# A change to a kernel

A Trainium2 kernel in raw Bass. Each change is traced through the code before it is run; then its result is given, and at the end why.

## The inputs

From the reference program:

~~~python
kernel_name = 'mk_dlrm_tower_d1_rec_r8_0c36bf'
~~~

The reference program's inputs, by name, type and shape:

~~~text
dense_ctx: float32 [2048, 16]
ids: int32 [2048, 16]
tbl_0: float32 [12500, 16]
tbl_1: float32 [1250, 16]
tbl_2: float32 [1000, 16]
tbl_3: float32 [1250, 16]
tbl_4: float32 [12500, 16]
tbl_5: float32 [125000, 16]
tbl_6: float32 [125000, 16]
tbl_7: float32 [125000, 16]
tbl_8: float32 [1250, 16]
tbl_9: float32 [1000, 16]
tbl_10: float32 [12500, 16]
tbl_11: float32 [1000, 16]
tbl_12: float32 [1250, 16]
tbl_13: float32 [12500, 16]
tbl_14: float32 [1250, 16]
tbl_15: float32 [1250, 16]
r_x0: float32 [2048, 39, 16]
W_top1: float32 [272, 512]
b_top1: float32 [512]
W_top2: float32 [512, 256]
b_top2: float32 [256]
W_top3: float32 [256, 1]
L0_rec_w: float32 [16, 16, 16]
L0_rec_alpha: float32 [624, 16]
L0_rec_hv: float32 [16, 16, 1]
~~~

## The kernel

This version passes the check below.

~~~python
from contextlib import ExitStack
import numpy as np
import concourse.bass as bass
from concourse import mybir
F32 = mybir.dt.float32
F32R = mybir.dt.float32r
F16 = mybir.dt.float16
BF16 = mybir.dt.bfloat16
I32 = mybir.dt.int32
ALU = mybir.AluOpType
ACT = mybir.ActivationFunctionType
AX_X = mybir.AxisListType.X
P = 128
VOCAB = [12500, 1250, 1000, 1250, 12500, 125000, 125000, 125000, 1250, 1000, 12500, 1000, 1250, 12500, 1250, 1250]
B, F, H, D, K = 2048, 39, 16, 16, 16
S = len(VOCAB)
E = S * D
REP = F
BLOCK = S * D
J = 8
ONE_HOT = [2, 9, 11, 1, 3, 8, 12]
ONE_HOT_LATE = ONE_HOT[:6]
GATHERED = [s for s in range(S) if s not in ONE_HOT_LATE]
RC = 125
CHUNKS = [VOCAB[s] // RC for s in ONE_HOT]
CHUNK0 = [sum(CHUNKS[:n]) for n in range(len(ONE_HOT))]
NCHUNK = sum(CHUNKS)
NCHUNK_LATE = sum(CHUNKS[:len(ONE_HOT_LATE)])
PARTS = 3
TILES = B // P
HALF = B // 2
HT = HALF // P
GB = 256
TPG = GB // P
SLOTS = 8
GROUPS = B // GB
STAGES = 3
HP = H // 2
F8 = -(-F // 8)
FM = 32
MC = J // 2
NC = MC + 1
EXW = MC * P + P
XLP = (NC + 1) // 2
N1, N2 = 512, 256
DC = 16
def first_value(f):
    return BLOCK * f // REP
def spread_runs():
    runs = []
    for lo, hi in ((0, FM), (FM, F)):
        for odd in (0, 1):
            fs = list(range(lo + odd, hi, 2))
            while fs:
                n = 1
                while n < len(fs) and first_value(fs[n]) == first_value(fs[0]) + 13 * n:
                    n += 1
                n -= n > 1 and first_value(fs[n - 1]) + J > E
                width = min(J, E - first_value(fs[0]))
                runs.append((fs[0], n, first_value(fs[0]), width))
                fs = fs[n:]
    return runs
RUNS = spread_runs()
NSMALL, NSMALL_LATE = len(ONE_HOT), len(ONE_HOT_LATE)
LOOKUPS = [(n, c) for n in range(NSMALL) for c in range(CHUNKS[n])]
SPLIT_FIRST = CHUNK0[3]
TAKE_AT = 5
SUM_AT, OPERANDS_AT, BLAST_AT, COEF_AT = 7, 10, 14, 17
DENSE_AT = 45
LATE_FIRST = 14
LATE_STEPS = 11
def late_lookups(step):
    if step < 0:
        return range(LATE_FIRST)
    if step >= LATE_STEPS:
        return range(0)
    return range(LATE_FIRST + (NCHUNK_LATE - LATE_FIRST) * step // LATE_STEPS,
                 LATE_FIRST + (NCHUNK_LATE - LATE_FIRST) * (step + 1) // LATE_STEPS)
def gathered_tables(g):
    return [s for s in GATHERED if g >= GROUPS // 2 or s not in ONE_HOT]
def gathered_by(g):
    return sum(16 * TPG * len(gathered_tables(n)) for n in range(g % 2, g + 1, 2))
def shape_constants():
    e = np.arange(F * BLOCK).reshape(F, D, D)
    first = np.array([first_value(f) for f in range(F)])[:, None, None, None]
    slot = (e[:, :, None, :] // REP) == first + np.arange(J)[None, None, :, None]
    slot_mask = np.zeros((F8 * 8, D, P), np.float32)
    slot_mask[0:F] = slot.reshape(F, D, P)
    slot_mask = slot_mask.reshape(F8, P, P).transpose(1, 0, 2).reshape(P, F8 * P)
    slot_block = (np.arange(P)[:, None] // D == np.arange(J)[None]).astype(np.float32)
    rows = np.arange(P)
    half = np.stack([rows // FM % 2 == 0, rows // FM % 2 == 1, rows // 64 == 0, rows // 64 == 1], 1)
    table_row = np.concatenate([np.arange(P)[:, None] * c + np.arange(c) for c in CHUNKS], 1)
    return slot_mask, np.concatenate([slot_block, half, table_row], 1).astype(np.float32)
def dlrm_tower(nc, ids, ids_t, small_tables, tables, x0_g, dense_t, alpha, w_hv, w1z, w1d, w2, b2, w3,
               slot_mask, masks, y):
    with ExitStack() as ctx:
        def sb(name, shape, dt=F32):
            return ctx.enter_context(nc.sbuf_tensor(name, shape, dt))
        def sem(name):
            return ctx.enter_context(nc.semaphore(name))
        ident = sb("ident", [P, P])
        ids_sb = sb("ids_sb", [P, TILES, S], I32)
        e_all = sb("e_all", [P, TILES * E])
        spread = sb("spread", [P, 2, TPG, EXW])
        xl = sb("xl", [P, 2, NC, GB])
        x0_main = sb("x0_main", [P, 2, HP, GB])
        x0_last = sb("x0_last", [P, 2, HP, GB])
        prod = sb("prod", [P, NC, HP, GB])
        coef = sb("coef", [P, NC, HP, 2 * K])
        z_sb = sb("z_sb", [P, 2, 2, GB])
        h1_sb = sb("h1_sb", [P, N1 // P, GB])
        h2_sb = sb("h2_sb", [P, N2 // P, GB])
        y_sb = sb("y_sb", [P, GROUPS, GB // 4])
        dense_sb = sb("dense_sb", [P, B], F32R)
        w1z_sb = sb("w1z_sb", [P, 2, N1])
        w1d_sb = sb("w1d_sb", [P, N1], F32R)
        w2_sb = sb("w2_sb", [P, N1 // P, N2])
        b2_sb = sb("b2_sb", [P, N2 // P])
        w3_sb = sb("w3_sb", [P, N2 // P])
        masks_sb = sb("masks_sb", [P, J + 4 + NCHUNK])
        block_sb, half_sb, row_sb = masks_sb[:, 0:J], masks_sb[:, J:J + 4], masks_sb[0:RC, J + 4:J + 4 + NCHUNK]
        parts = sb("parts", [RC, NCHUNK, PARTS, D], BF16)
        ids_h = sb("ids_h", [RC, NSMALL, B], F16)
        onehot = sb("onehot", [RC, SLOTS, HALF], BF16)
        alpha_sb = sb("alpha_sb", [P, F8, K])
        w_hv_sb = sb("w_hv_sb", [P, K * H + K])
        wh_sb = sb("wh_sb", [P, K, H])
        bsum_sb = sb("bsum_sb", [P, F + 1, K])
        arena = prod[:, :, :, :].rearrange("p c h b -> p (c h b)")
        at = [0]
        def early(n):
            at[0] += n
            assert at[0] <= NC * HP * GB
            return arena[:, at[0] - n:at[0]]
        mask_sb = early(F8 * P)
        alpha_block = early(F8 * 8 * K).rearrange("p (c f k) -> p c f k", c=F8, f=8)
        wblock = early(K * J * H).rearrange("p (k j h) -> p k j h", k=K, j=J)
        blast = early(K * 2 * 8 * J).rearrange("p (k h f j) -> p k h f j", k=K, h=2, j=J)
        table_sb = early(NCHUNK * D)[0:RC, :].rearrange("p (c d) -> p c d", d=D)
        rest_sb = early((NCHUNK - SPLIT_FIRST) * D)[0:RC, :].rearrange("p (c d) -> p c d", d=D)
        ids_i = early(STAGES * HALF)[0:RC, :].bitcast(I32).rearrange("p (a b) -> p a b", a=STAGES)
        dense_f = [spread[:, a, :, :].rearrange("p t c -> p (t c)")[:, 0:HALF] for a in range(2)]
        w1d_f = z_sb[:, 0, :, :].rearrange("p a b -> p (a b)")
        bank = [ctx.enter_context(nc.psum_tensor(f"bank{i}", [P, 512], F32)) for i in range(8)]
        z_ps = bank[0:2]
        t_ps = bank[2:4]
        h1_ps = bank[4:6]
        h2_ps = h1_ps[1]
        y_ps = h1_ps[0]
        look_ps = bank[6:8]
        b_ps, c_ps, c4_ps = bank[0:2], bank[2], bank[3]
        prep_in = sem("prep_in")
        masks_in = sem("masks_in")
        coef_in = sem("coef_in")
        table_in = sem("table_in")
        mlp_in = sem("mlp_in")
        pads_done = sem("pads_done")
        dense_in = sem("dense_in")
        dense_zeroed = sem("dense_zeroed")
        dense_high = sem("dense_high")
        dense_low = sem("dense_low")
        ident_done = sem("ident_done")
        ids_in = sem("ids_in")
        staged = [sem(f"staged{i}") for i in range(STAGES)]
        ids_ready = sem("ids_ready")
        wh_done = sem("wh_done")
        alpha_spread = sem("alpha_spread")
        bsum_done = sem("bsum_done")
        bsum_copied = sem("bsum_copied")
        lhs_done = sem("lhs_done")
        c_done = sem("c_done")
        coef_done = sem("coef_done")
        split_step = sem("split_step")
        onehot_ready = sem("onehot_ready")
        onehot_used = sem("onehot_used")
        looked_up = sem("looked_up")
        gathered = [sem(f"gathered{i}") for i in range(2)]
        x0_in = [sem(f"x0_in{i}") for i in range(2)]
        spread_ready = sem("spread_ready")
        transposed = sem("transposed")
        xl_ready = sem("xl_ready")
        product_ready = sem("product_ready")
        contracted = sem("contracted")
        z_ready = sem("z_ready")
        h1_summed = sem("h1_summed")
        h1_ready = sem("h1_ready")
        h2_summed = sem("h2_summed")
        h2_ready = sem("h2_ready")
        y_summed = sem("y_summed")
        y_ready = sem("y_ready")
        stored = sem("stored")
        PREP_LOADS, MLP_LOADS, X0_LOADS, DENSE_LOADS = 2, 4, 4, 12
        block = ctx.enter_context(nc.Block())
        @block.sync
        def _(sp):
            sp.dma_start(table_sb, small_tables.rearrange("p (c d) -> p c d", d=D)).then_inc(table_in, 16)
            sp.dma_start(masks_sb[:, :], masks).then_inc(masks_in, 16)
            sp.dma_start(alpha_sb[:, :, :], alpha.rearrange("(c p) k -> p c k", p=P)).then_inc(prep_in, 16)
            sp.dma_start(mask_sb, slot_mask).then_inc(prep_in, 16)
            sp.dma_start(w_hv_sb[:, :], w_hv.unsqueeze(0).broadcast_to([J, D, K * H + K])).then_inc(coef_in, 16)
            sp.wait_ge(dense_zeroed, 3)
            for q in range(4):
                rows = slice(32 * q, 32 * q + DC + 1)
                for a in range(2):
                    sp.dma_start(dense_f[a][rows, :], dense_t[:, a * HALF:(a + 1) * HALF]).then_inc(dense_in, 16)
                sp.dma_start(w1d_f[rows, :], w1d).then_inc(dense_in, 16)
            def load_x0(g, p):
                if g >= 2:
                    sp.wait_ge(product_ready, NC * (g - 1))
                mine = x0_g[g:g + 1]
                for j in range(2):
                    sp.dma_start(x0_main[64 * j:64 * j + 2 * FM, p, :, :],
                                 mine[0, :, 0:FM, :]).then_inc(x0_in[p], 16)
                for odd in range(2):
                    sp.dma_start(x0_last[64 * odd:64 * odd + 64, p, :, :],
                                 mine[0, odd, FM:FM + 8, :].unsqueeze(1).broadcast_to(
                                     [8, J, HP * GB])).then_inc(x0_in[p], 16)
            load_x0(0, 0)
            load_x0(1, 1)
            sp.dma_start(w1z_sb[:, :, :], w1z.rearrange("(a p) n -> p a n", p=P)).then_inc(mlp_in, 16)
            sp.dma_start(w2_sb[:, :, :], w2.rearrange("(a p) n -> p a n", p=P)).then_inc(mlp_in, 16)
            sp.dma_start(w3_sb[:, :], w3.rearrange("(a p) n -> p (a n)", p=P),
                         allow_slow_non_contiguous=True).then_inc(mlp_in, 16)
            for g in range(2, GROUPS):
                load_x0(g, g % 2)
            sp.wait_ge(y_ready, GROUPS)
            sp.dma_start(y.rearrange("(g q b) a -> q g (b a)", g=GROUPS, q=4), y_sb[0:97:32, :, :]).then_inc(stored, 16)
            sp.wait_ge(stored, 16)
        @block.gpsimd
        def _(pool):
            pool.dma_start(ids_sb[:, :, :], ids.rearrange("(t p) s -> p t s", p=P)).then_inc(ids_in, 16)
            pool.memset(ident[:, :], 0.0).then_inc(ident_done, 1)
            pool.wait_ge(ident_done, 1)
            pool.affine_select(out=ident[:, :], in_=ident[:, :], compare_op=ALU.not_equal, fill=1.0, base=0,
                               pattern=[[-1, P]], channel_multiplier=1).then_inc(ident_done, 1)
            pool.wait_ge(ids_in, 16)
            for g in range(GROUPS):
                if g >= 2:
                    pool.wait_ge(gathered[g % 2], gathered_by(g - 2))
                for t in range(g * TPG, (g + 1) * TPG):
                    for s in gathered_tables(g):
                        pool.indirect_dma_start(
                            out=e_all[:, t * E + s * D:t * E + (s + 1) * D], out_offset=None,
                            in_=tables[s], in_offset=bass.IndirectOffsetOnAxis(ap=ids_sb[:, t, s:s + 1], axis=0),
                        ).then_inc(gathered[g % 2], 16)
        @block.scalar
        def _(act):
            def stage_ids(i):
                n, a = i % NSMALL, i // NSMALL
                act.dma_start(ids_i[:, i % STAGES, :], ids_t[n:n + 1, a * HALF:(a + 1) * HALF].broadcast_to(
                    [RC, HALF])).then_inc(staged[i % STAGES], 16)
            def cast_ids(i):
                n, a = i % NSMALL, i // NSMALL
                act.wait_ge(staged[i % STAGES], 16 * (i // STAGES + 1))
                act.activation(ids_h[:, n, a * HALF:(a + 1) * HALF], ids_i[:, i % STAGES, :], ACT.Copy).then_inc(ids_ready, 1)
                if i + STAGES < NSMALL + NSMALL_LATE:
                    act.wait_ge(ids_ready, i + 1)
                    stage_ids(i + STAGES)
            for i in range(STAGES):
                stage_ids(i)
            act.dma_start(b2_sb[:, :], b2.rearrange("(a p) -> p a", p=P), allow_slow_non_contiguous=True).then_inc(mlp_in, 16)
            for i in range(NSMALL):
                cast_ids(i)
            act.wait_ge(dense_in, 16 * DENSE_LOADS)
            for a in range(2):
                act.activation(dense_sb[:, a * HALF:(a + 1) * HALF], dense_f[a], ACT.Copy).then_inc(dense_high, 1)
            act.activation(w1d_sb[:, :], w1d_f, ACT.Copy).then_inc(dense_high, 1)
            for i in range(NSMALL, NSMALL + NSMALL_LATE):
                cast_ids(i)
            def spread_group(g, p):
                act.wait_ge(gathered[p], gathered_by(g))
                act.wait_ge(looked_up, NSMALL if g < GROUPS // 2 else NSMALL + NSMALL_LATE)
                last = None
                for f0, count, i0, width in RUNS:
                    for odd in range(2):
                        src = window(g, i0, count, width)
                        if f0 < FM:
                            dst = spread[:, p, :, 0:MC * P].rearrange("p t (j h f) -> p t j h f", j=J, h=2)[
                                :, :, 0:width, odd, f0:f0 + 2 * count - 1:2]
                        else:
                            dst = spread[:, p, :, MC * P:EXW].rearrange("p t (h f j) -> p t h f j", h=2, f=8)[
                                :, :, odd, f0 - FM:f0 - FM + 2 * count - 1:2, 0:width].rearrange("p t f j -> p t j f")
                        last = act.activation(dst, src, ACT.Copy)
                last.then_inc(spread_ready, 1)
            def window(g, i0, count, width):
                first = e_all[:, g * TPG * E + i0:g * TPG * E + i0 + 1]
                return bass.AP(first.tensor, first.offset, [list(first.ap[0]), [E, TPG], [1, width], [13, count]])
            def copy_xl(g, p):
                for i in range(XLP):
                    act.wait_ge(transposed, XLP * g + (i + 1))
                    n = min(2, NC - 2 * i)
                    act.activation(xl[:, p, 2 * i:2 * i + n, :],
                                   t_ps[(p + i) % 2][:, 0:n * GB].rearrange("p (a b) -> p a b", a=n),
                                   ACT.Copy).then_inc(xl_ready, 1)
            def relu1(m):
                for i in range(2):
                    act.wait_ge(h1_summed, 2 * m + (i + 1))
                    act.activation(h1_sb[:, 2 * i:2 * i + 2, :],
                                   h1_ps[i][:, :].rearrange("p (a b) -> p a b", a=2), ACT.Relu).then_inc(h1_ready, 1)
            def relu2(m):
                act.wait_ge(h2_summed, m + 1)
                for a in range(2):
                    act.activation(h2_sb[:, a, :], h2_ps[:, a * GB:(a + 1) * GB], ACT.Relu,
                                   bias=b2_sb[:, a:a + 1]).then_inc(h2_ready, 1)
            def copy_y(m):
                act.wait_ge(y_summed, m + 1)
                act.activation(y_sb[:, m, :], y_ps[:, 0:GB // 4], ACT.Copy).then_inc(y_ready, 1)
            def copy_z(g, p):
                act.wait_ge(contracted, NC * (g + 1))
                act.activation(z_sb[:, p, :, :], z_ps[p][:, :].rearrange("p (a b) -> p a b", a=2),
                               ACT.Copy).then_inc(z_ready, 1)
            act.wait_ge(pads_done, 1)
            act.wait_ge(mlp_in, 16 * MLP_LOADS)
            spread_group(0, 0)
            copy_xl(0, 0)
            spread_group(1, 1)
            for g in range(GROUPS):
                p = g % 2
                if g < GROUPS - 1:
                    copy_xl(g + 1, 1 - p)
                if g > 0:
                    relu1(g - 1)
                if g < GROUPS - 2:
                    spread_group(g + 2, p)
                if g > 0:
                    relu2(g - 1)
                    copy_y(g - 1)
                copy_z(g, p)
            relu1(GROUPS - 1)
            relu2(GROUPS - 1)
            copy_y(GROUPS - 1)
        @block.vector
        def _(dve):
            for a in range(2):
                dve.memset(dense_f[a], 0.0).then_inc(dense_zeroed, 1)
            dve.memset(w1d_f, 0.0).then_inc(dense_zeroed, 1)
            def split_dense():
                dve.wait_ge(dense_high, 3)
                for a in range(2):
                    cols = slice(a * HALF, (a + 1) * HALF)
                    dve.tensor_tensor(dense_sb[64:P, cols], dense_f[a][64:P, :], dense_sb[64:P, cols],
                                      ALU.subtract).then_inc(dense_low, 1)
                for q in (32, 96):
                    dve.tensor_tensor(w1d_sb[q:q + 32, :], w1d_f[q:q + 32, :], w1d_sb[q:q + 32, :],
                                      ALU.subtract).then_inc(dense_low, 1)
                dve.wait_ge(dense_low, 4)
                pads = spread[:, :, :, MC * P:EXW].rearrange("p a t (h c) -> p (a t) h c", h=2)
                dve.memset(pads[:, :, :, (F - FM) * J - 1:64], 0.0).then_inc(pads_done, 1)
            def split_tables(part, chunks):
                rows = table_sb[:, chunks, :]
                rest = rest_sb[:, 0:chunks.stop - chunks.start, :]
                dve.tensor_copy(parts[:, chunks, 0, :], rows).then_inc(split_step, 1)
                dve.wait_ge(split_step, 4 * part + 1)
                dve.tensor_tensor(rest, rows, parts[:, chunks, 0, :], ALU.subtract).then_inc(split_step, 1)
                dve.wait_ge(split_step, 4 * part + 2)
                dve.tensor_copy(parts[:, chunks, 1, :], rest).then_inc(split_step, 1)
                dve.wait_ge(split_step, 4 * part + 3)
                dve.tensor_tensor(parts[:, chunks, 2, :], rest, parts[:, chunks, 1, :], ALU.subtract).then_inc(split_step, 1)
            def spread_alpha():
                dve.wait_ge(prep_in, 16 * PREP_LOADS)
                dve.tensor_tensor(alpha_block, alpha_sb[:, :, :].unsqueeze(2).broadcast_to([P, F8, 8, K]),
                                  block_sb.unsqueeze(1).unsqueeze(3).broadcast_to([P, F8, 8, K]),
                                  ALU.mult).then_inc(alpha_spread, 1)
            def coef_operands():
                dve.wait_ge(coef_in, 16)
                dve.tensor_tensor(wh_sb[:, :, :], w_hv_sb[:, 0:K * H].rearrange("p (k h) -> p k h", k=K),
                                  w_hv_sb[:, K * H:].unsqueeze(2).broadcast_to([P, K, H]), ALU.mult).then_inc(wh_done, 1)
                dve.wait_ge(wh_done, 1)
                dve.tensor_tensor(wblock, wh_sb[:, :, :].unsqueeze(2).broadcast_to([P, K, J, H]),
                                  block_sb.unsqueeze(1).unsqueeze(3).broadcast_to([P, K, J, H]),
                                  ALU.mult).then_inc(lhs_done, 1)
            def spread_sums():
                dve.wait_ge(bsum_done, 1)
                dve.tensor_copy(bsum_sb[:, 0:FM, :],
                                b_ps[0][:, :].rearrange("p (f k) -> p f k", k=K)).then_inc(bsum_copied, 1)
                dve.tensor_copy(bsum_sb[:, FM:FM + 8, :],
                                b_ps[1][:, 0:8 * K].rearrange("p (f k) -> p f k", k=K)).then_inc(bsum_copied, 1)
                dve.wait_ge(bsum_copied, 2)
                for h in range(2):
                    dve.tensor_tensor(
                        blast[:, :, h, :, :], bsum_sb[:, FM:FM + 8, :].rearrange("p f k -> p k f").unsqueeze(3).broadcast_to([P, K, 8, J]),
                        block_sb.unsqueeze(1).unsqueeze(2).broadcast_to([P, K, 8, J]), ALU.mult).then_inc(lhs_done, 1)
            def copy_coef():
                dve.wait_ge(c_done, 1)
                for h in range(2):
                    dve.tensor_scalar(
                        coef[:, 0:MC, :, h * K:(h + 1) * K].rearrange("p c a k -> p (c a) k"),
                        c_ps[:, :].rearrange("p (k c) -> p c k", k=K), half_sb[:, h:h + 1], None,
                        ALU.mult).then_inc(coef_done, 1)
                    dve.tensor_scalar(
                        coef[:, MC, :, h * K:(h + 1) * K],
                        c4_ps[:, 0:K * H].rearrange("p (k a h) -> p h a k", k=K, h=2)[:, h], half_sb[:, 2 + h:3 + h], None,
                        ALU.mult).then_inc(coef_done, 1)
            def make_onehot(a, i):
                n, c = LOOKUPS[i]
                at = a * NCHUNK + i
                if at >= SLOTS:
                    dve.wait_ge(onehot_used, at - SLOTS + 1)
                if c == 0:
                    dve.wait_ge(ids_ready, a * NSMALL + n + 1)
                dve.tensor_scalar(onehot[:, at % SLOTS, :], ids_h[:, n, a * HALF:(a + 1) * HALF],
                                  row_sb[:, i:i + 1], None, ALU.is_equal).then_inc(onehot_ready, 1)
            def take_rows(a, n):
                dve.wait_ge(onehot_used, a * NCHUNK + CHUNK0[n] + CHUNKS[n])
                s = ONE_HOT[n]
                dve.tensor_reduce(
                    e_all[:, :].rearrange("p (t i) -> p t i", i=E)[:, a * HT:(a + 1) * HT, s * D:(s + 1) * D],
                    look_ps[(a * NSMALL + n) % 2][:, 0:HT * PARTS * D].rearrange("p (t c d) -> p t d c", t=HT, c=PARTS),
                    AX_X, ALU.add).then_inc(looked_up, 1)
            def lookup_step(a, i):
                make_onehot(a, i)
                n, c = LOOKUPS[i]
                if n > 0 and c == TAKE_AT:
                    take_rows(a, n - 1)
            dve.wait_ge(table_in, 16)
            split_tables(0, slice(0, SPLIT_FIRST))
            dve.wait_ge(masks_in, 16)
            for i in range(NCHUNK):
                lookup_step(0, i)
                if i == 3:
                    dve.wait_ge(split_step, 4)
                    split_tables(1, slice(SPLIT_FIRST, NCHUNK))
                if i == SUM_AT:
                    spread_alpha()
                if i == OPERANDS_AT:
                    coef_operands()
                if i == BLAST_AT:
                    spread_sums()
                if i == DENSE_AT:
                    split_dense()
            take_rows(0, NSMALL - 1)
            copy_coef()
            for i in late_lookups(-1):
                lookup_step(1, i)
            for g in range(GROUPS):
                p = g % 2
                dve.wait_ge(x0_in[p], 16 * X0_LOADS * (g // 2 + 1))
                for c in range(NC):
                    dve.wait_ge(xl_ready, XLP * g + (c // 2 + 1))
                    if g > 0:
                        dve.wait_ge(contracted, NC * (g - 1) + (c + 1))
                    x0 = x0_main if c < MC else x0_last
                    dve.tensor_tensor(prod[:, c, :, :], x0[:, p, :, :],
                                      xl[:, p, c, :].unsqueeze(1).broadcast_to([P, HP, GB]),
                                      ALU.mult).then_inc(product_ready, 1)
                    if NC * g + c > 0:
                        for i in late_lookups(NC * g + c - 1):
                            lookup_step(1, i)
                    if NC * g + c == LATE_STEPS:
                        take_rows(1, NSMALL_LATE - 1)
        @block.tensor
        def _(pe):
            def sum_alpha():
                pe.wait_ge(prep_in, 16 * PREP_LOADS)
                pe.wait_ge(alpha_spread, 1)
                for c in range(F8):
                    last = pe.matmul(b_ps[c // 4][:, c % 4 * P:(c % 4 + 1) * P], mask_sb[:, c * P:(c + 1) * P],
                                     alpha_block[:, c, :, :].rearrange("p f k -> p (f k)"), start=True, stop=True)
                last.then_inc(bsum_done, 1)
            def make_coef(k):
                if k == 0:
                    pe.wait_ge(bsum_copied, 2)
                    pe.wait_ge(lhs_done, 3)
                for j in range(2):
                    for odd in range(2):
                        row = 64 * j + 32 * odd
                        pe.matmul(c_ps[row:row + FM, k * MC * HP:(k + 1) * MC * HP], bsum_sb[:, 0:FM, k],
                                  wblock[:, k, j::2, odd::2], start=True, stop=True)
                last = pe.matmul(c4_ps[:, k * H:(k + 1) * H], blast[:, k, :, :, :].rearrange("p h f j -> p (h f j)"),
                                 wh_sb[:, k, :], start=True, stop=True)
                if k == K - 1:
                    last.then_inc(c_done, 1)
            def look_up(a, i):
                n, c = LOOKUPS[i]
                at = a * NCHUNK + i
                turn = a * NSMALL + n
                if c == 0 and turn >= 2:
                    pe.wait_ge(looked_up, turn - 1)
                pe.wait_ge(onehot_ready, at + 1)
                for t in range(HT):
                    last = pe.matmul(look_ps[turn % 2][:, t * PARTS * D:(t + 1) * PARTS * D],
                                     onehot[:, at % SLOTS, t * P:(t + 1) * P],
                                     parts[:, i, :, :].rearrange("p c d -> p (c d)"),
                                     start=(c == 0 and t == 0), stop=(c == CHUNKS[n] - 1), skip_group_check=True)
                last.then_inc(onehot_used, 1)
            pe.wait_ge(split_step, 4)
            made = 0
            for i in range(NCHUNK):
                if i == SPLIT_FIRST:
                    pe.wait_ge(split_step, 8)
                look_up(0, i)
                if i == SUM_AT:
                    sum_alpha()
                while made < K and i >= COEF_AT + made * (NCHUNK - 1 - COEF_AT) // (K - 1):
                    make_coef(made)
                    made += 1
            def transpose_values(g, p):
                pe.wait_ge(spread_ready, g + 1)
                for i in range(XLP):
                    if g > 0 or i >= 2:
                        pe.wait_ge(xl_ready, XLP * g + (i - 1))
                    for c in range(2 * i, min(2 * i + 2, NC)):
                        for t in range(TPG):
                            col = c % 2 * GB + t * P
                            last = pe.transpose(t_ps[(p + i) % 2][:, col:col + P],
                                                spread[:, p, t, c * P:(c + 1) * P], ident[:, :])
                    last.then_inc(transposed, 1)
            def contract(g, p, c):
                pe.wait_ge(product_ready, NC * g + (c + 1))
                for a in range(2):
                    for q in range(4):
                        last = pe.matmul(z_ps[p][32 * q:32 * q + 32, a * GB:(a + 1) * GB], coef[:, c, 4 * a + q, :],
                                         prod[:, c, 4 * a + q, :], start=(c == 0 and a == 0), stop=(c == NC - 1),
                                         skip_group_check=True)
                last.then_inc(contracted, 1)
            def layer1(m, p, i):
                if m > 0 and i == 0:
                    pe.wait_ge(y_ready, m)
                for a in range(2):
                    out = h1_ps[i][:, a * GB:(a + 1) * GB]
                    cols = slice((2 * i + a) * P, (2 * i + a + 1) * P)
                    pe.matmul(out, w1d_sb[:, cols], dense_sb[:, m * GB:(m + 1) * GB], start=True, stop=False)
                    pe.matmul(out, w1z_sb[:, 0, cols], z_sb[:, p, 0, :], start=False, stop=False)
                    last = pe.matmul(out, w1z_sb[:, 1, cols], z_sb[:, p, 1, :], start=False, stop=True)
                last.then_inc(h1_summed, 1)
            def layer2(m):
                pe.wait_ge(h1_ready, 2 * m + 2)
                for a in range(2):
                    for c in range(N1 // P):
                        last = pe.matmul(h2_ps[:, a * GB:(a + 1) * GB], w2_sb[:, c, a * P:(a + 1) * P],
                                         h1_sb[:, c, :], start=(c == 0), stop=(c == N1 // P - 1))
                last.then_inc(h2_summed, 1)
            def layer3(m):
                pe.wait_ge(h2_ready, 2 * m + 2)
                for a in range(2):
                    for q in range(4):
                        last = pe.matmul(y_ps[32 * q:32 * q + 1, 0:GB // 4], w3_sb[:, a:a + 1],
                                         h2_sb[:, a, q * (GB // 4):(q + 1) * (GB // 4)], start=(a == 0), stop=(a == 1))
                last.then_inc(y_summed, 1)
            for i in late_lookups(-1):
                look_up(1, i)
            pe.wait_ge(ident_done, 2)
            pe.wait_ge(coef_done, 4)
            pe.wait_ge(mlp_in, 16 * (MLP_LOADS))
            pe.wait_ge(dense_low, 4)
            transpose_values(0, 0)
            for g in range(GROUPS):
                p = g % 2
                if g < GROUPS - 1:
                    transpose_values(g + 1, 1 - p)
                for c in range(NC):
                    contract(g, p, c)
                    if g > 0 and c == 0:
                        pe.wait_ge(z_ready, g)
                    if g > 0 and c < 2:
                        layer1(g - 1, 1 - p, c)
                    if g > 0 and c == 3:
                        layer2(g - 1)
                    for i in late_lookups(NC * g + c):
                        look_up(1, i)
                if g > 0:
                    layer3(g - 1)
            pe.wait_ge(z_ready, GROUPS)
            m, p = GROUPS - 1, (GROUPS - 1) % 2
            layer1(m, p, 0)
            layer1(m, p, 1)
            layer2(m)
            layer3(m)
def kernel(dense_ctx, ids, r_x0, W_top1, b_top1, W_top2, b_top2, W_top3, L0_rec_w, L0_rec_alpha, L0_rec_hv, **tables):
    import numpy as _np
    import concourse.bacc as _bacc
    from concourse import mybir as _mybir
    from concourse.bass_utils import run_bass_kernel_spmd as _run
    flat = lambda a: _np.ascontiguousarray(_np.asarray(a))
    ids, w1, hv = flat(ids), flat(W_top1), flat(L0_rec_hv)
    slot_mask, masks = shape_constants()
    x0 = _np.zeros((B, FM + 8, H), _np.float32)
    x0[:, 0:F] = flat(r_x0)
    arrays = {
        "ids": ids,
        "ids_t": flat(ids[:, ONE_HOT].T),
        **{f"tbl_{s}": flat(tables[f"tbl_{s}"]) for s in GATHERED},
        "x0_g": flat(x0.reshape(GROUPS, GB, FM + 8, HP, 2).transpose(0, 4, 2, 3, 1).reshape(GROUPS, 2, FM + 8, HP * GB)),
        "small_tables": _np.concatenate([flat(tables[f"tbl_{s}"]).reshape(RC, -1) for s in ONE_HOT], 1),
        "dense_t": _np.concatenate([flat(dense_ctx).T, _np.ones((1, B), _np.float32)], 0),
        "alpha": _np.concatenate([flat(L0_rec_alpha), _np.zeros(((8 * F8 - F) * S, K), _np.float32)], 0),
        "w_hv": _np.concatenate([flat(L0_rec_w).transpose(2, 0, 1).reshape(D, K * H), hv[:, :, 0].T], 1),
        "w1z": flat(w1[:K * H].reshape(K, H, N1).transpose(1, 0, 2).reshape(K * H, N1)),
        "w1d": _np.concatenate([w1[K * H:], flat(b_top1)[None]], 0),
        "w2": flat(W_top2),
        "b2": flat(b_top2),
        "w3": flat(W_top3),
        "slot_mask": slot_mask,
        "masks": masks,
    }
    nc = _bacc.Bacc("TRN2", target_bir_lowering=False, num_devices=1)
    aps = {n: nc.dram_tensor(n, a.shape, _mybir.dt.from_np(a.dtype), kind="ExternalInput").ap() for n, a in arrays.items()}
    table_aps = {s: aps.pop(f"tbl_{s}") for s in GATHERED}
    y = nc.dram_tensor("y", (B, 1), _mybir.dt.float32, kind="ExternalOutput").ap()
    dlrm_tower(nc, tables=table_aps, y=y, **aps)
    return _run(nc, [arrays], core_ids=[0]).results[0]["y"]
~~~

## The check

Each version is built for the chip and then run in the instruction-level simulator with its race detector on. The run must end, and the outputs must be finite and agree with the reference within bounds. A version can fail by a data race, a semaphore race, a deadlock, NaN or inf, wrong values, a read of memory that it has not written, or a refusal by the build. The simulator fills memory that was never written with NaN and refuses most reads of bytes that still belong to an earlier tile.

## Change 1, to the kernel above

~~~diff
--- before.py
+++ after.py
@@ -67,6 +67,10 @@
 TAKE_AT = 5
 SUM_AT, OPERANDS_AT, BLAST_AT, COEF_AT = 7, 10, 14, 17
 DENSE_AT = 45
+SPLIT_FROM = 2
+Z_LOW_AT, H1_LOW_AT = 1, (2, 3)
+LAYER1_AT, LAYER2_AT = (1, 2), 3
+TRANSPOSES_AT = 1
 LATE_FIRST = 14
 LATE_STEPS = 11
 def late_lookups(step):
@@ -121,7 +125,6 @@
         masks_sb = sb("masks_sb", [P, J + 4 + NCHUNK])
         block_sb, half_sb, row_sb = masks_sb[:, 0:J], masks_sb[:, J:J + 4], masks_sb[0:RC, J + 4:J + 4 + NCHUNK]
         parts = sb("parts", [RC, NCHUNK, PARTS, D], BF16)
-        ids_h = sb("ids_h", [RC, NSMALL, B], F16)
         onehot = sb("onehot", [RC, SLOTS, HALF], BF16)
         alpha_sb = sb("alpha_sb", [P, F8, K])
         w_hv_sb = sb("w_hv_sb", [P, K * H + K])
@@ -142,13 +145,22 @@
         ids_i = early(STAGES * HALF)[0:RC, :].bitcast(I32).rearrange("p (a b) -> p a b", a=STAGES)
         dense_f = [spread[:, a, :, :].rearrange("p t c -> p (t c)")[:, 0:HALF] for a in range(2)]
         w1d_f = z_sb[:, 0, :, :].rearrange("p a b -> p (a b)")
+        with nc.sbuf_tensor("ids_h", [RC, NSMALL, B], F16) as ids_h:
+            pass
+        splits = sb("splits", [P, NSMALL * B // 2], F32R)
+        w1z_parts = splits[:, 0:4 * N1].rearrange("p (i a n) -> p i a n", i=2, a=2)
+        w2_parts = splits[:, 4 * N1:8 * N1].rearrange("p (i a n) -> p i a n", i=2, a=N1 // P)
+        z_high, z_low = [splits[:, n * N1:(n + 1) * N1].rearrange("p (a b) -> p a b", a=2) for n in (8, 9)]
+        h1_high, h1_low = [splits[:, n * N1:(n + 2) * N1].rearrange("p (a b) -> p a b", a=N1 // P) for n in (10, 12)]
         bank = [ctx.enter_context(nc.psum_tensor(f"bank{i}", [P, 512], F32)) for i in range(8)]
         z_ps = bank[0:2]
         t_ps = bank[2:4]
         h1_ps = bank[4:6]
-        h2_ps = h1_ps[1]
-        y_ps = h1_ps[0]
         look_ps = bank[6:8]
+        def h2_ps(m):
+            return h1_ps[1] if m < SPLIT_FROM else look_ps[0]
+        def y_ps(m):
+            return h1_ps[0] if m < SPLIT_FROM else look_ps[1]
         b_ps, c_ps, c4_ps = bank[0:2], bank[2], bank[3]
         prep_in = sem("prep_in")
         masks_in = sem("masks_in")
@@ -183,6 +195,10 @@
         product_ready = sem("product_ready")
         contracted = sem("contracted")
         z_ready = sem("z_ready")
+        weights_high = sem("weights_high")
+        weights_low = sem("weights_low")
+        z_low_ready = sem("z_low_ready")
+        h1_low_ready = sem("h1_low_ready")
         h1_summed = sem("h1_summed")
         h1_ready = sem("h1_ready")
         h2_summed = sem("h2_summed")
@@ -293,23 +309,28 @@
                     act.activation(xl[:, p, 2 * i:2 * i + n, :],
                                    t_ps[(p + i) % 2][:, 0:n * GB].rearrange("p (a b) -> p a b", a=n),
                                    ACT.Copy).then_inc(xl_ready, 1)
-            def relu1(m):
-                for i in range(2):
-                    act.wait_ge(h1_summed, 2 * m + (i + 1))
-                    act.activation(h1_sb[:, 2 * i:2 * i + 2, :],
-                                   h1_ps[i][:, :].rearrange("p (a b) -> p a b", a=2), ACT.Relu).then_inc(h1_ready, 1)
+            def relu1(m, i):
+                act.wait_ge(h1_summed, 2 * m + (i + 1))
+                out = h1_sb[:, :, :] if m < SPLIT_FROM else h1_high
+                act.activation(out[:, 2 * i:2 * i + 2, :],
+                               h1_ps[i][:, :].rearrange("p (a b) -> p a b", a=2), ACT.Relu).then_inc(h1_ready, 1)
             def relu2(m):
                 act.wait_ge(h2_summed, m + 1)
                 for a in range(2):
-                    act.activation(h2_sb[:, a, :], h2_ps[:, a * GB:(a + 1) * GB], ACT.Relu,
+                    act.activation(h2_sb[:, a, :], h2_ps(m)[:, a * GB:(a + 1) * GB], ACT.Relu,
                                    bias=b2_sb[:, a:a + 1]).then_inc(h2_ready, 1)
             def copy_y(m):
                 act.wait_ge(y_summed, m + 1)
-                act.activation(y_sb[:, m, :], y_ps[:, 0:GB // 4], ACT.Copy).then_inc(y_ready, 1)
+                act.activation(y_sb[:, m, :], y_ps(m)[:, 0:GB // 4], ACT.Copy).then_inc(y_ready, 1)
             def copy_z(g, p):
                 act.wait_ge(contracted, NC * (g + 1))
-                act.activation(z_sb[:, p, :, :], z_ps[p][:, :].rearrange("p (a b) -> p a b", a=2),
+                out = z_sb[:, p, :, :] if g < SPLIT_FROM else z_high
+                act.activation(out, z_ps[p][:, :].rearrange("p (a b) -> p a b", a=2),
                                ACT.Copy).then_inc(z_ready, 1)
+            def round_weights():
+                act.wait_ge(onehot_ready, NCHUNK + NCHUNK_LATE)
+                act.activation(w1z_parts[:, 0, :, :], w1z_sb[:, :, :], ACT.Copy).then_inc(weights_high, 1)
+                act.activation(w2_parts[:, 0, :, :], w2_sb[:, :, :], ACT.Copy).then_inc(weights_high, 1)
             act.wait_ge(pads_done, 1)
             act.wait_ge(mlp_in, 16 * MLP_LOADS)
             spread_group(0, 0)
@@ -317,17 +338,22 @@
             spread_group(1, 1)
             for g in range(GROUPS):
                 p = g % 2
-                if g < GROUPS - 1:
-                    copy_xl(g + 1, 1 - p)
-                if g > 0:
-                    relu1(g - 1)
-                if g < GROUPS - 2:
-                    spread_group(g + 2, p)
+                for c in range(NC):
+                    if g < GROUPS - 1 and c == TRANSPOSES_AT:
+                        copy_xl(g + 1, 1 - p)
+                    for i in range(2):
+                        if g > 0 and c == LAYER1_AT[i]:
+                            relu1(g - 1, i)
                 if g > 0:
                     relu2(g - 1)
                     copy_y(g - 1)
+                if g == SPLIT_FROM:
+                    round_weights()
                 copy_z(g, p)
-            relu1(GROUPS - 1)
+                if g < GROUPS - 2:
+                    spread_group(g + 2, p)
+            for i in range(2):
+                relu1(GROUPS - 1, i)
             relu2(GROUPS - 1)
             copy_y(GROUPS - 1)
         @block.vector
@@ -413,6 +439,19 @@
                 n, c = LOOKUPS[i]
                 if n > 0 and c == TAKE_AT:
                     take_rows(a, n - 1)
+            def split_weights():
+                dve.wait_ge(weights_high, 2)
+                for parts_of, weights in ((w1z_parts, w1z_sb), (w2_parts, w2_sb)):
+                    dve.tensor_tensor(parts_of[:, 1, :, :], weights[:, :, :], parts_of[:, 0, :, :],
+                                      ALU.subtract).then_inc(weights_low, 1)
+            def make_z_low(m, p):
+                dve.wait_ge(z_ready, m + 1)
+                dve.tensor_tensor(z_low, z_ps[p][:, :].rearrange("p (a b) -> p a b", a=2), z_high,
+                                  ALU.subtract).then_inc(z_low_ready, 1)
+            def make_h1_low(m, i):
+                dve.wait_ge(h1_ready, 2 * m + (i + 1))
+                dve.scalar_tensor_tensor(h1_low[:, 2 * i:2 * i + 2, :], h1_ps[i][:, :].rearrange("p (a b) -> p a b", a=2), 0.0,
+                                         h1_high[:, 2 * i:2 * i + 2, :], ALU.max, ALU.subtract).then_inc(h1_low_ready, 1)
             dve.wait_ge(table_in, 16)
             split_tables(0, slice(0, SPLIT_FIRST))
             dve.wait_ge(masks_in, 16)
@@ -449,6 +488,17 @@
                             lookup_step(1, i)
                     if NC * g + c == LATE_STEPS:
                         take_rows(1, NSMALL_LATE - 1)
+                    if g == SPLIT_FROM + 1 and c == 0:
+                        split_weights()
+                    if g > SPLIT_FROM and c == Z_LOW_AT:
+                        make_z_low(g - 1, 1 - p)
+                    for i in range(2):
+                        if g > SPLIT_FROM and c == H1_LOW_AT[i]:
+                            make_h1_low(g - 1, i)
+            m, p = GROUPS - 1, (GROUPS - 1) % 2
+            make_z_low(m, p)
+            for i in range(2):
+                make_h1_low(m, i)
         @block.tensor
         def _(pe):
             def sum_alpha():
@@ -514,28 +564,51 @@
                                          prod[:, c, 4 * a + q, :], start=(c == 0 and a == 0), stop=(c == NC - 1),
                                          skip_group_check=True)
                 last.then_inc(contracted, 1)
+            def split_product(out, weights, k, cols, high, low, start, stop):
+                pe.matmul(out, weights[:, 0, k, cols], high, start=start, stop=False)
+                pe.matmul(out, weights[:, 1, k, cols], high, start=False, stop=False)
+                return pe.matmul(out, weights[:, 0, k, cols], low, start=False, stop=stop)
             def layer1(m, p, i):
-                if m > 0 and i == 0:
+                if 0 < m <= SPLIT_FROM and i == 0:
                     pe.wait_ge(y_ready, m)
+                if i == 0:
+                    pe.wait_ge(z_ready, m + 1)
+                    if m >= SPLIT_FROM:
+                        pe.wait_ge(weights_low, 2)
+                        pe.wait_ge(z_low_ready, m - SPLIT_FROM + 1)
                 for a in range(2):
                     out = h1_ps[i][:, a * GB:(a + 1) * GB]
                     cols = slice((2 * i + a) * P, (2 * i + a + 1) * P)
                     pe.matmul(out, w1d_sb[:, cols], dense_sb[:, m * GB:(m + 1) * GB], start=True, stop=False)
-                    pe.matmul(out, w1z_sb[:, 0, cols], z_sb[:, p, 0, :], start=False, stop=False)
-                    last = pe.matmul(out, w1z_sb[:, 1, cols], z_sb[:, p, 1, :], start=False, stop=True)
+                    for k in range(2):
+                        if m < SPLIT_FROM:
+                            last = pe.matmul(out, w1z_sb[:, k, cols], z_sb[:, p, k, :], start=False, stop=(k == 1))
+                        else:
+                            last = split_product(out, w1z_parts, k, cols, z_high[:, k, :], z_low[:, k, :],
+                                                 False, k == 1)
                 last.then_inc(h1_summed, 1)
             def layer2(m):
                 pe.wait_ge(h1_ready, 2 * m + 2)
+                if m == SPLIT_FROM:
+                    pe.wait_ge(looked_up, NSMALL + NSMALL_LATE)
+                if m >= SPLIT_FROM:
+                    pe.wait_ge(h1_low_ready, 2 * (m - SPLIT_FROM) + 2)
                 for a in range(2):
+                    out, cols = h2_ps(m)[:, a * GB:(a + 1) * GB], slice(a * P, (a + 1) * P)
                     for c in range(N1 // P):
-                        last = pe.matmul(h2_ps[:, a * GB:(a + 1) * GB], w2_sb[:, c, a * P:(a + 1) * P],
-                                         h1_sb[:, c, :], start=(c == 0), stop=(c == N1 // P - 1))
+                        if m < SPLIT_FROM:
+                            last = pe.matmul(out, w2_sb[:, c, cols], h1_sb[:, c, :], start=(c == 0), stop=(c == N1 // P - 1))
+                        else:
+                            last = split_product(out, w2_parts, c, cols, h1_high[:, c, :], h1_low[:, c, :],
+                                                 c == 0, c == N1 // P - 1)
                 last.then_inc(h2_summed, 1)
             def layer3(m):
                 pe.wait_ge(h2_ready, 2 * m + 2)
+                if m > SPLIT_FROM:
+                    pe.wait_ge(y_ready, m)
                 for a in range(2):
                     for q in range(4):
-                        last = pe.matmul(y_ps[32 * q:32 * q + 1, 0:GB // 4], w3_sb[:, a:a + 1],
+                        last = pe.matmul(y_ps(m)[32 * q:32 * q + 1, 0:GB // 4], w3_sb[:, a:a + 1],
                                          h2_sb[:, a, q * (GB // 4):(q + 1) * (GB // 4)], start=(a == 0), stop=(a == 1))
                 last.then_inc(y_summed, 1)
             for i in late_lookups(-1):
@@ -547,21 +620,19 @@
             transpose_values(0, 0)
             for g in range(GROUPS):
                 p = g % 2
-                if g < GROUPS - 1:
-                    transpose_values(g + 1, 1 - p)
                 for c in range(NC):
+                    if g < GROUPS - 1 and c == TRANSPOSES_AT:
+                        transpose_values(g + 1, 1 - p)
                     contract(g, p, c)
-                    if g > 0 and c == 0:
-                        pe.wait_ge(z_ready, g)
-                    if g > 0 and c < 2:
-                        layer1(g - 1, 1 - p, c)
-                    if g > 0 and c == 3:
+                    for i in range(2):
+                        if g > 0 and c == LAYER1_AT[i]:
+                            layer1(g - 1, 1 - p, i)
+                    if g > 0 and c == LAYER2_AT:
                         layer2(g - 1)
                     for i in late_lookups(NC * g + c):
                         look_up(1, i)
                 if g > 0:
                     layer3(g - 1)
-            pe.wait_ge(z_ready, GROUPS)
             m, p = GROUPS - 1, (GROUPS - 1) % 2
             layer1(m, p, 0)
             layer1(m, p, 1)
~~~

### Trace

1. Diff hunks in order.
- Constants: `SPLIT_FROM = 2`, and positions inside the five-chunk loop.
- `ids_h` moves into a `with` that closes at once. `splits` [P, 7168] F32R follows, cut into `w1z_parts`, `w2_parts`, `z_high`, `z_low`, `h1_high`, `h1_low`.
- `h2_ps(m)`, `y_ps(m)`: banks 5 and 4 for m < 2, banks 6 and 7 after.
- Four new semaphores.
- ACT: `relu1(m, i)`, `copy_z` into `z_high`, `round_weights`; the loop is reordered and `spread_group(g + 2)` comes last.
- DVE: `split_weights`, `make_z_low`, `make_h1_low`, plus a tail for m = 7.
- PE: `split_product`; `layer1`, `layer2`, `layer3` get new waits; transposes move to c = 1 and layer1 to c = 1, 2. The `z_ready` waits at c = 0 and after the loop are removed.

2. Sizes. `ids_h` takes 7*2048*2 = 28672 bytes per partition and `splits` takes 7168*4 = 28672. With scoped release `splits` lands on the freed bytes, so total space does not grow. The slices in units of N1 = 512 are 0-4 (2*2*512), 4-8 (2*4*256), 8, 9 (2*256 each), 10-12 and 12-14 (4*256 each). The end is 14*512 = 7168, and every rearrange divides.

3. Does anything write `splits` while `ids_h` is live? The only readers of `ids_h` are the `make_onehot` calls. CHUNKS are 8,8,8,10,10,10,10, so NCHUNK = 64 and NCHUNK_LATE = 54. `round_weights` waits for `onehot_ready` >= 118, which is every one-hot. It precedes `copy_z(2)`, the first `z_high` write, on ACT. DVE writes to `splits` follow `weights_high` or later semaphores. The `ids_h` writes are earlier casts on ACT, and DVE had waited for all of them through `ids_ready` before its last one-hots. The alias is ordered. Whether the builder objects to a handle used after its scope closes is not visible in the printed lines; both users only take access patterns.

4. Operand legality. `make_z_low` reads one PSUM tensor and one SBUF tensor; `make_h1_low` likewise, with immediate 0.0. The Trainium skill's PSUM page allows VectorE at most one PSUM tensor input, so both fit. `split_weights` has two SBUF inputs, both starting at partition 0. The F32R results are written by ACT Copy/Relu or DVE subtract, so each matmul operand has a rounding producer. `scalar_tensor_tensor` computes max(x,0) - high, the relu remainder. Weights and activations give high*high + low*high + high*low, losing only low*low.

5. First-write sources. `w1z_sb` and `w2_sb` are loaded before ACT passes `mlp_in`, and DVE reads them only after `weights_high` 2. `w1z_parts` and `w2_parts` are complete at `weights_low` 2, which PE awaits in `layer1` for m >= 2; layer2(2) is later on PE.

6. Single-buffered `z_high`. `copy_z(3)` writes it while layer1(2) and `make_z_low(2)` are its readers. ACT runs relu1(2,1) first, which waits for `h1_summed` 6; PE reached that after `z_low_ready` 1. Both readers are done. For g = 7 the same chain uses `h1_summed` 14. `z_low`(m) follows `z_ready` m+1, hence `copy_z(m)`, hence layer1(m-1). This closes too.

7. `h1_high`: relu1(3,0) follows relu2(2), which waited for `h2_summed` 3, and layer2(2) had waited for `h1_low_ready` 2. `h1_low`(3) follows `h1_ready` 7. No reader remains.

8. z banks after the removed `z_ready` wait. contract(2,0) overwrites bank 0, read by `copy_z(0)`. PE waited for `z_ready` 1 in layer1(0), at g = 1, c = 1. contract(4,0) overwrites bank 0 read by `make_z_low(2)`; layer1(2) at g = 3 waited for `z_low_ready` 1. In between, PE writes only the other z bank. ACT and DVE never read one z bank together, since DVE waits for `z_ready`.

9. Banks 4 and 5. relu1(m,i) and `make_h1_low(m,i)` are serialized by `h1_ready` 2m+i+1. layer1(3) must follow both reads of m = 2: layer2(2) waited for `h1_ready` 6 and `h1_low_ready` 2. layer1(2) must follow copy_y(1) on bank 4 and relu2(1) on bank 5: the condition `0 < m <= SPLIT_FROM` includes m = 2 and waits for `y_ready` 2. Ordered.

10. Banks 6 and 7. layer2(2) waits for `looked_up` 7+6 = 13, the last `take_rows`. layer2(3) rewrites bank 6 after layer3(2) waited for `h2_ready` 6, covering relu2(2). layer3(3) waits for `y_ready` 3, covering copy_y(2). Accumulation groups there run one after another, each opening with start, so clearing bank bits does not break an open sum.

11. Transposes. Transpose n = 3g+i uses bank n%2 and waits for n-1 copies. At g = 0, transposes of group 1 wait for `xl_ready` 2, 3, 4; ACT gives 3 before the loop and 4 from its first `copy_xl(1)`. The `xl` half rewritten by `copy_xl(g + 1)` was read by products of g-1, covered by `copy_z(g-1)` waiting for contracted 5g. `spread_group(g + 2)` writes a half whose transposes ended before the last copy of `copy_xl(g)`.

12. Late lookups. Steps 0..10 run on DVE after products 1..11 and on PE after contracts 0..10. Step 10 on PE is g = 2, c = 0; DVE issues its one-hots after product(2,1), which needs `xl_ready` 7 and contracted 7, both old. `take_rows(1, 5)` follows. PE's new stop at g = 1, c = 1 needs spread_group(2), which ACT issues after copy_z(0), needing contracted 5 only. No loop forms.

13. Deadlock at g = 2 and 3. `round_weights` follows copy_y(1), which needs layer3(1) after contract(2,4); DVE reaches product(2,4) with no ACT wait on round. spread_group(4) needs `looked_up` 13 from (2,1). At g = 3: product 0, `split_weights` (weights_high from g = 2), product 1, `make_z_low(2)` (z_ready 3). PE contract 1, then layer1(2,0). DVE product 2, then waits for `h1_ready` 5; ACT has done copy_xl(4), which PE's transposes feed before contract 1. PE contract 2, layer1(2,1). DVE product 3, waits for 6, then product 4. PE layer2 needs `h1_low_ready` 2, already reachable; layer3 needs relu2(2). All advance.

14. Last trip. In-loop z lows cover m = 2..6 (5) and the tail adds one: 7-2+1 = 6. h1 lows reach 12 = 2*5+2. layer1(7) itself waits for `z_ready` 8, replacing the removed line. `y_ready` ends at 8 for the store.

15. Weighing. No fault was met. The riskiest access is the reuse of `ids_h` bytes by `splits`, closed by `act.wait_ge(onehot_ready, NCHUNK + NCHUNK_LATE)`. Next is the overwrite of the shared `z_high`, closed by relu1's wait on `h1_summed`. Residual doubt lies with the builder's view of the closed scope and of F32R. The forecast is a pass.

Verdict before the run: it passes the check (chance of passing: 88 in 100).

### Result

The version passed the check.

## Why change 1 passed

A near version deadlocked:

~~~text
DeadlockException: Deadlock detected!
simulate(): machine quiescent with 50 timeline(s) still parked — deadlock:
  core 0 I-1240: parked on SemWait { wait: SyncWait { sync_type: semaphore, id: 125, ant_name: Some("onehot_used"), wait_mode: sem_ge_imm, wait_value: Some(100), wait_reg: None }, receive_overhead_ns: 7 }
  core 0 I-2491: parked on SemWait { wait: SyncWait { sync_type: semaphore, id: 133, ant_name: Some("xl_ready"), wait_mode: sem_ge_imm, wait_value: Some(7), wait_reg: None }, receive_overhead_ns: 29 }
[cut]
~~~

From that version to this one:

~~~diff
--- before.py
+++ after.py
@@ -310,10 +310,9 @@
                                    t_ps[(p + i) % 2][:, 0:n * GB].rearrange("p (a b) -> p a b", a=n),
                                    ACT.Copy).then_inc(xl_ready, 1)
-            def relu1(m):
-                for i in range(2):
-                    act.wait_ge(h1_summed, 2 * m + (i + 1))
-                    out = h1_sb[:, :, :] if m < SPLIT_FROM else h1_high
-                    act.activation(out[:, 2 * i:2 * i + 2, :],
-                                   h1_ps[i][:, :].rearrange("p (a b) -> p a b", a=2), ACT.Relu).then_inc(h1_ready, 1)
+            def relu1(m, i):
+                act.wait_ge(h1_summed, 2 * m + (i + 1))
+                out = h1_sb[:, :, :] if m < SPLIT_FROM else h1_high
+                act.activation(out[:, 2 * i:2 * i + 2, :],
+                               h1_ps[i][:, :].rearrange("p (a b) -> p a b", a=2), ACT.Relu).then_inc(h1_ready, 1)
             def relu2(m):
                 act.wait_ge(h2_summed, m + 1)
@@ -340,8 +339,10 @@
             for g in range(GROUPS):
                 p = g % 2
-                if g > 0:
-                    relu1(g - 1)
-                if g < GROUPS - 1:
-                    copy_xl(g + 1, 1 - p)
+                for c in range(NC):
+                    if g < GROUPS - 1 and c == TRANSPOSES_AT:
+                        copy_xl(g + 1, 1 - p)
+                    for i in range(2):
+                        if g > 0 and c == LAYER1_AT[i]:
+                            relu1(g - 1, i)
                 if g > 0:
                     relu2(g - 1)
@@ -352,5 +353,6 @@
                 if g < GROUPS - 2:
                     spread_group(g + 2, p)
-            relu1(GROUPS - 1)
+            for i in range(2):
+                relu1(GROUPS - 1, i)
             relu2(GROUPS - 1)
             copy_y(GROUPS - 1)
~~~

The fragile place is ACT's order at g = 1. PE issues `transpose_values(g + 1, 1 - p)` at c = 1, before `layer1(g - 1, 1 - p, i)`. For group 2 its three rounds wait for `xl_ready` 5, 6 and 7. The count is 6 after `copy_xl(1, 1)`, so 7 must come from the first copy of `copy_xl(2, 0)`. ACT now runs `copy_xl(g + 1, 1 - p)` at `c == TRANSPOSES_AT` ahead of `relu1(g - 1, i)`, the same order as PE.

The near version put `relu1(g - 1)` first. At g = 1 it needs `h1_summed` 1, which PE's layer1(0) gives only after the group 2 transposes. PE waits for ACT's copy and ACT waits for PE's layer. The message shows PE's side: I-2491 parked on `xl_ready` 7. ACT's park is in the cut part, so it is likely.

I-1240, `onehot_used` 100, is a follower. PE had finished late steps 0 to 5, which is 14 + 40*6//11 = 35 late lookups, so the count stood at 64 + 35 = 99.

The deciding rule is a cycle of waits between in-order instruction streams. It is read from the code and agrees with the message.

On a chip. No chip run of this version is shown, and a pass in the simulator leaves that open.

The trace in hindsight. The forecast was right, but the nearest danger was only partly closed. Step 13 touches it at g = 3: "ACT has done copy_xl(4), which PE's transposes feed before contract 1".

Step 10 is false where it says that the accumulation groups in banks 6 and 7 run one after another: `layer3` loops over `a` outside `q`, so four groups are open at once in `y_ps(m)`, which is bank 7 from m = 2. They start at partition `32 * q`, each in its own quadrant, and the Trainium skill's PSUM page says that `first_mm` clears bits only in the quadrants written, so no open sum is broken. Step 12 is incomplete: for PE's stop at g = 1 it lists spread_group(2) and concludes "No loop forms" without the transposes' `xl_ready` 5, 6, 7 or the place of `copy_xl(2, 0)` before relu1(0). Step 11 counts such waits only at g = 0. Step 15 ranks the `ids_h` reuse and `z_high` first and omits the ACT order that failed in the near version.

Step 3 left the builder's view of the closed scope open and step 15 added F32R; the pass settles both for this build and simulator.

To carry over. When transposes and a layer's matmuls change places on PE, compare that order with the order of the copies and relus on ACT, and run the first trip where both occur (here g = 1) with each semaphore's count.
